# A change to a kernel

A Trainium2 kernel in raw Bass. Each change is traced through the code before it is run; then its result is given, and at the end why.

## The inputs

From the reference program:

~~~python
kernel_name = 'mk_flamingo_gated_d2_seqx_r8_1cfba3'
~~~

The reference program's inputs, by name, type and shape:

~~~text
x: float32 [8, 128, 128]
ctx_1024: float32 [8, 77, 128]
mask_BxSxS2_bk1: bool [8, 128, 77]
g_xattn: float32 [2]
g_ffn: float32 [2]
L0_xattn_W_merge: float32 [128, 128]
L0_xattn_b_merge: float32 [128]
L0_ffn_dw_kernel: float32 [128, 1, 3]
L0_ffn_dw_bias: float32 [128]
L0_ffn_pw_w: float32 [128, 128]
L0_ffn_pw_b: float32 [128]
L0_ffn_router_w: float32 [8, 128]
L0_ffn_router_b: float32 [8]
L0_ffn_expert_w: float32 [8, 128, 128]
L0_ffn_expert_b: float32 [8, 128]
L0_ffn_out_w: float32 [128, 128]
L0_ffn_out_b: float32 [128]
L0_ffn_norm_w: float32 [128]
L0_ffn_ff_down_w: float32 [32, 128]
L0_ffn_ff_down_b: float32 [32]
L0_ffn_ff_up_w: float32 [128, 32]
L0_ffn_ff_up_b: float32 [128]
L1_xattn_W_q: float32 [128, 128]
L1_xattn_b_q: float32 [128]
L1_xattn_W_k: float32 [128, 128]
L1_xattn_b_k: float32 [128]
L1_xattn_W_v: float32 [128, 128]
L1_xattn_b_v: float32 [128]
L1_ffn_router_w: float32 [64, 128]
L1_ffn_correction_bias: float32 [64]
L1_ffn_up_w: float32 [64, 128, 64]
L1_ffn_down_w: float32 [64, 64, 128]
L1_ffn_shared_up_w: float32 [128, 256]
L1_ffn_shared_down_w: float32 [256, 128]
~~~

## The kernel

This version passes the check below. Parts that the changes do not touch are left out, as marked.

~~~python
from contextlib import ExitStack
import concourse.bass as bass
from concourse import mybir
F32 = mybir.dt.float32
F32R = mybir.dt.float32r
U8 = mybir.dt.uint8
ALU = mybir.AluOpType
ACT = mybir.ActivationFunctionType
AX_X = mybir.AxisListType.X
P = 128
NEG_INF = -1e9
PAD = -3.0e38
PICKED = 3.0e38
IS_PICKED = 1.0e38
def columns(**widths):
    at, out = 0, {}
    for name, width in widths.items():
        out[name] = slice(at, at + width)
        at += width
    return out, at
def layout(D, E0, E1, HID, KD):
    cols = columns(merge_T=D, wk=D, wv=D, bk=1, wq_T=D, bq=1, pw_T=D, dwk=KD, dwb=1, pwb=1, r0_T=E0, outw_T=D,
                   ffd_T=HID, r1_T=E1)
    rows = columns(gates=4, b_merge=D, r0b=E0, out_b=D, norm_w=D, ff_up_b=D, b_v=D, r1b=E1)
    return cols, rows
def flamingo_kernel(nc, x, ctx_tok, ctx_T, mask, w_cols, w_rows, expert_T, expert_b, ff_up, up_w, down_w, out):
    L, B, D = x.shape
    LK = ctx_tok.shape[0]
    E0 = expert_T.shape[1] // D
    HID = ff_up.shape[0]
    E1, HI, SH = 64, 64, 256
    KD = 3
    (C, _), (R, NR) = layout(D, E0, E1, HID, KD)
    T = 4
    HALVES = B // T
    N = T * P
    G8 = 8
    EG = E1 // G8
    TOPG = 4
    GW = 512
    EPG = GW // HI
    JB = GW // P
    GROUPS = 1 + E1 * HI // GW
    SHARED_J = SH // P
    U = HALVES * JB
    SCALE = float(D) ** -0.5
    assert L == P and D == P and LK <= P and N == 512 and 2 * E1 == P
    assert (GROUPS - 3) % 2 == 0
    with ExitStack() as ctx:
        def sb(name, shape, dt=F32):
            return ctx.enter_context(nc.sbuf_tensor(name, shape, dt))
        def halves(name, shape, dt=F32):
            return [sb(f"{name}{h}", shape, dt) for h in range(HALVES)]
        early_r = sb("early_r", [P, 8 * N], F32R)
        taken = {"early_r": 0}
        def carve(arena, shape):
            size = 1
            for n in shape[1:]:
                size *= n
            at = taken[arena.name]
            taken[arena.name] = at + size
            assert at + size <= arena.shape[1]
            ap = arena[0:shape[0], at:at + size]
            if len(shape) == 3:
                ap = ap.rearrange("p (a b) -> p a b", b=shape[2])
            return ap
# ... lines 67 to 70 left out
        W = sb("W", [P, w_cols.shape[1]])
        rows = sb("rows", [P, NR])
# ... lines 73 to 76 left out
        NB = E0 * P + N
# ... lines 78 to 96 left out
        featT = halves("featT", [P, N])
        KT = halves("KT", [P, T * LK])
        WK = halves("WK", [P, T * LK])
        bqK = halves("bqK", [1, T * LK])
        V = halves("V", [LK, T, P])
# ... lines 102 to 106 left out
        G = halves("G", [LK, T, P])
# ... lines 108 to 111 left out
        y_hi = [carve(early_r, [P, N]) for _ in range(HALVES)]
        y_lo = [carve(early_r, [P, N]) for _ in range(HALVES)]
        lv = halves("lv", [P, T, 16])
        top = halves("top", [P, T, 32])
        mr = halves("mr", [P, T, 16])
        mid = halves("mid", [P, T])
        rw = halves("rw", [P, T, E0])
# ... lines 119 to 148 left out
        banks = [ctx.enter_context(nc.psum_tensor(f"bank{n}", [P, 512], F32)) for n in range(8)]
        z_bank, c_bank, acc_bank, T_bank = banks[0:2], banks[2:4], banks[4:6], banks[6:8]
        def F(p, n):
            return banks[4 * p + n]
        def tiles(ap):
            return ap.rearrange("p (t n) -> p t n", t=T)
        per = {
# ... lines 156 to 169 left out
        sems = {name: ctx.enter_context(nc.semaphore(name)) for name in per}
        def sem(name):
            return ctx.enter_context(nc.semaphore(name))
# ... lines 173 to 176 left out
        grows_ready, exp_rounded, exp_split, dve_chain = sem("grows_ready"), sem("exp_rounded"), sem("exp_split"), sem("dve_chain")
        ew_pool, ew_dve = sem("ew_pool"), sem("ew_dve")
# ... lines 179 to 182 left out
        def dve_chunks(n):
            return (n + DVE_SHARE // 2) // DVE_SHARE
        def wait_weighted(eng, n):
            if dve_chunks(n + 1) > dve_chunks(n):
                eng.wait_ge(ew_dve, dve_chunks(n + 1))
            else:
                eng.wait_ge(ew_pool, n + 1 - dve_chunks(n + 1))
        def ez_bank(p, c):
            return F(p, (0, 1, 3)[c % 3])
        def weight_chunk(engine, p, c):
            t, half = divmod(c, 2)
            return engine.tensor_tensor(
                ew[:, t % 2, half * 512:(half + 1) * 512].rearrange("p (e o) -> p e o", o=P),
                es[:, (p * 2 * T + c) % 3, :].rearrange("p (e o) -> p e o", o=P),
                rw[p][:, t, half * 4:half * 4 + 4].unsqueeze(2).broadcast_to([P, 4, P]), ALU.mult)
        def wait(eng, name, p, k=None):
            eng.wait_ge(sems[name], p * per[name] + (per[name] if k is None else k))
        def signal(instruction, name):
            instruction.then_inc(sems[name], 1)
        STAGES = 22
        DVE_SHARE = 4
        def run_stages(front):
            for k in range(STAGES):
                for p in range(HALVES):
                    front(k, p)
        def run_groups(eng, group):
            group(1, 1)
            with eng.Fori(0, (GROUPS - 3) // 2) as i:
                group(i * 2 + 2, 0)
                group(i * 2 + 3, 1)
            group(GROUPS - 1, 0)
        SHARED_UNITS = HALVES * SHARED_J
        AHEAD = 4
        def base(q):
            if isinstance(q, int):
                return SHARED_UNITS + (q - 1) * U if q else 0
            return q * U + (SHARED_UNITS - U)
        def later(n, k):
            return not isinstance(n, int) or n >= k
        def group_columns(q):
            if isinstance(q, int):
                at = SH + (q - 1) * GW if q else 0
                return slice(at, at + (GW if q else SH))
            return bass.ds(q * GW + (SH - GW), GW)
# ... lines 227 to 243 left out
        def _(pool):
# ... lines 245 to 252 left out
            pool.wait_ge(ident_ready, 1)
            nc.gpsimd.tensor_tensor(pick[:], ident[:, 0:E1], ident[:, E1:], ALU.add).then_inc(ident_ready, 1)
            nc.gpsimd.memset(neg_inf[:], NEG_INF).then_inc(consts_ready, 1)
            nc.gpsimd.memset(ones2f[:], 1.0).then_inc(consts_ready, 1)
            def power(n, p):
                wait(pool, f"ln_var{n}", p)
                signal(nc.gpsimd.tensor_tensor(rstd[p][:], veps[p][:], neg_half[:], ALU.pow), f"ln_rstd{n}")
            def first_weights(q):
                pool.wait_ge(up_loaded, 16)
                pool.wait_ge(down_loaded, 16)
                w = group_columns(q)
                n = w.stop - w.start
                for hi, lo, src, ready in ((wu_hi, wu_lo, up_sb, wu_ready), (wd_hi, wd_lo, down_sb, wd_ready)):
                    nc.gpsimd.tensor_copy(hi[q][:, 0:n], src[:, w]).then_inc(ready, 1)
                    pool.wait_ge(ready, q * 2 + 1)
                    nc.gpsimd.tensor_tensor(lo[q][:, 0:n], src[:, w], hi[q][:, 0:n].bitcast(F32),
                                            ALU.subtract).then_inc(ready, 1)
            def add_row(dst, src, n, name):
                signal(nc.gpsimd.tensor_tensor(dst, src, grows[:, n:n + 1, :].broadcast_to([P, T, P]), ALU.add), name)
            def front(k, p):
                if k == 0:
# ... lines 274 to 279 left out
                    else:
                        pool.wait_ge(gates_ready, 1)
                        for n, (name, gate) in enumerate((("b_merge", 0), ("ff_up_b", 2), ("b_v", 1))):
                            nc.gpsimd.tensor_scalar(grows[:, n, :], rows[:, R[name]], tg[:, gate:gate + 1], None,
                                                    ALU.mult).then_inc(grows_ready, 1)
                        pool.wait_ge(exp_rounded, 2)
                        nc.gpsimd.tensor_tensor(exp_lo[:], expT[:], exp_hi[:].bitcast(F32), ALU.subtract).then_inc(exp_split, 1)
                elif k == 2:
                    if p == 0:
# ... lines 289 to 291 left out
                elif k == 3:
                    if p == 0:
                        nc.gpsimd.tensor_tensor(eb2[:], eb2[:].bitcast(F32), neg_row1[:].broadcast_to([2, NB]),
                                                ALU.mult).then_inc(exp_split, 1)
                        pool.wait_ge(exp_split, 2)
                        nc.gpsimd.tensor_tensor(eb2[:], eb2[:].bitcast(F32), eb[:], ALU.add).then_inc(exp_split, 1)
                elif k == 5:
                    power(1, p)
# ... lines 300 to 302 left out
                elif k == 12:
                    wait(pool, "h_ready", p)
                    signal(nc.gpsimd.tensor_scalar(cv[p][:], hp[p][:], tg[:, 2:3], None, ALU.mult), "gh_ready")
                    wait(pool, "gh_ready", p)
                    signal(nc.gpsimd.tensor_tensor(xb[p][:], xb[p][:], cv[p][:], ALU.add), "x1h_ready")
                elif k == 9:
                    wait(pool, "rw_ready", p)
                    for c in range(2 * T):
                        n = p * 2 * T + c
# ... lines 312 to 326 left out
                elif k == 18:
                    power(4, p)
                    if p == 1:
                        first_weights(1)
                        nc.gpsimd.tensor_copy(sel[1][:].rearrange("p (e i) -> p e i", i=HI),
                                              pick[:, 0:EPG].unsqueeze(2).broadcast_to([P, EPG, HI])).then_inc(sel_ready, 1)
            def unit(n, r):
                pool.wait_ge(hid_done, n + 1)
                pool.wait_ge(squared, n + 1)
                if later(n, 4):
                    pool.wait_ge(down_done, n - 3)
                nc.gpsimd.tensor_tensor(hid_lo[r % 4][:], hid[r % 2][:], hid_hi[r % 4][:].bitcast(F32),
                                        ALU.subtract).then_inc(lo_done, 1)
            def group(q, parity):
                for r in range(U):
                    unit(base(q) + r, r)
            run_stages(front)
            for r in range(SHARED_UNITS):
                unit(r, r)
            run_groups(pool, group)
        @block.scalar
        def _(act):
            act.dma_start(rows[:], w_rows.broadcast_to([P, NR])).then_inc(rows_loaded, 16)
            act.dma_start(ctxT[:], ctx_T).then_inc(attn_w_loaded, 16)
            act.dma_start(mask_in[:], mask).then_inc(attn_w_loaded, 16)
            act.dma_start(expT[:], expert_T).then_inc(expT_loaded, 16)
            act.dma_start(eb[:], expert_b.broadcast_to([2, NB])).then_inc(expT_loaded, 16)
            act.wait_ge(rows_loaded, 16)
            nc.scalar.activation(tg[:], rows[:, R["gates"]], ACT.Tanh).then_inc(gates_ready, 1)
            def table(n, function):
                nc.scalar.activation(unused[:, n:n + 1], tg[:, 0:1], function)
            def expert_silu(p, c):
                n = p * 2 * T + c
                wait(act, "ez_done", p, c + 1)
                if n >= 3:
                    wait_weighted(act, n - 3)
                signal(nc.scalar.activation(es[:, n % 3, :], ez_bank(p, c)[:], ACT.Silu), "ez_silu")
            def front(k, p):
                if k == 1:
                    wait(act, "q_T", p)
                    signal(nc.scalar.copy(featT[p][:], F(p, 0)[:]), "qT_copied")
                    if p == 0:
                        act.wait_ge(expT_loaded, 32)
                        nc.scalar.copy(exp_hi[:], expT[:]).then_inc(exp_rounded, 1)
                        nc.scalar.copy(eb2[:], eb[:]).then_inc(exp_rounded, 1)
                elif k == 4:
                    wait(act, "kv_done", p)
                    signal(nc.scalar.activation(KT[p][:], F(p, 2)[:, 0:T * LK], ACT.Identity, bias=W[:, C["bk"]]), "kv_copied")
                    signal(nc.scalar.copy(V[p][:], tiles(F(p, 3)[0:LK, :])), "kv_copied")
                    if p == 1:
                        table(4, ACT.Silu)
# ... lines 378 to 380 left out
                        last = nc.scalar.activation(att[p][:, t, :], att[p][:, t, :], ACT.Exp, bias=nmx[p][:, t:t + 1],
                                                    accum_out=total[p][:, t:t + 1])
                    signal(last, "att_exp")
                elif k == 6:
                    wait(act, "wk_done", p)
                    signal(nc.scalar.copy(WK[p][:], F(p, 0)[:, 0:T * LK]), "wk_copied")
                    signal(nc.scalar.copy(bqK[p][:], F(p, 3)[0:1, 0:T * LK]), "wk_copied")
                elif k == 3:
                    wait(act, "G_done", p)
                    signal(nc.scalar.copy(G[p][:], tiles(F(p, 0)[0:LK, :])), "G_copied")
                elif k == 5:
                    wait(act, "u_T", p)
                    signal(nc.scalar.copy(ucv[p][:, :, KD - 1:], tiles(F(p, 2)[:])), "uT_copied")
                elif k == 7:
                    wait(act, "pw_done", p)
                    signal(nc.scalar.activation(featT[p][:], F(p, 1)[:], ACT.Silu, bias=W[:, C["pwb"]]), "pw_silu")
                    wait(act, "y_ready", p)
                    signal(nc.scalar.copy(y_hi[p][:], featT[p][:]), "y_rounded")
                elif k == 8:
                    expert_silu(0, p)
                    wait(act, "lmid_ready", p)
                    signal(nc.scalar.activation(rw[p][:], rw[p][:], ACT.Tanh), "ltanh")
                elif k == 9:
                    for c in range(0 if p else 2, 2 * T):
                        expert_silu(p, c)
                elif k == 10:
                    wait(act, "comb_T", p)
                    signal(nc.scalar.copy(featT[p][:], F(p, 2)[:]), "comb_copied")
                elif k == 11:
                    wait(act, "hp_done", p)
                    for t in range(T):
                        last = nc.scalar.activation(cv[p][:, t, :], F(p, 0)[:, t * P:(t + 1) * P], ACT.Square, scale=float(D) ** -0.5,
                                                    accum_out=total[p][:, t:t + 1])
                    signal(last, "ssq_ready")
                    if p == 1:
                        table(0, ACT.Gelu)
                elif k == 12:
                    wait(act, "h_T", p)
                    signal(nc.scalar.copy(featT[p][:], F(p, 1)[:]), "hT_copied")
                elif k == 13:
                    wait(act, "ffd_done", p)
                    signal(nc.scalar.activation(gl[p][:], F(p, 2)[0:HID, :], ACT.Gelu, bias=ffu[:, P:P + 1]), "gelu_ready")
                    if p == 1:
                        table(1, ACT.Exp)
                elif k == 15:
                    wait(act, "q2_T", p)
                    signal(nc.scalar.copy(featT[p][:], F(p, 1)[:]), "q2T_copied")
                elif k == 16:
                    wait(act, "max2_ready", p)
# ... lines 430 to 433 left out
                elif k == 17:
                    wait(act, "P_T", p)
                    signal(nc.scalar.copy(G[p][:], tiles(F(p, 1)[0:LK, :])), "PT_copied")
                    if p == 1:
                        table(2, ACT.Sigmoid)
                elif k == 18:
                    wait(act, "xf_T", p)
                    signal(nc.scalar.copy(featT[p][:], F(p, 1)[:]), "xfT_copied")
                    signal(nc.scalar.copy(x_hi[p][:], F(p, 1)[:]), "xf_rounded")
                elif k == 19:
                    wait(act, "logits1", p)
                    signal(nc.scalar.activation(sg[p][:], tiles(F(p, 0)[:, 0:T * E1]), ACT.Sigmoid), "sigmoid")
                    if p == 1:
                        table(3, ACT.Sqrt)
                        for h in range(HALVES):
                            wait(act, "x3_T", h)
                            signal(nc.scalar.copy(featT[h][:], F(h, 2)[:]), "x3T_copied")
                elif k == 20:
                    wait(act, "c_ready", p)
# ... lines 453 to 457 left out
            def rounded(n, r):
                act.wait_ge(u_done, n + 1)
                if later(n, 4):
                    act.wait_ge(down_done, n - 3)
                nc.scalar.activation(hid_hi[r % 4][:], u[r % 4][:], ACT.Square).then_inc(squared, 1)
            def positive(n, r):
                act.wait_ge(z_done, n + 1)
                act.wait_ge(u_done, n - 3)
                nc.scalar.activation(relu[r % 4][:], z_bank[r % 2][:], ACT.Relu).then_inc(relu_done, 1)
# ... lines 467 to 484 left out
            def shared():
                for r in range(SHARED_UNITS):
                    act.wait_ge(z_done, r + 1)
                    nc.scalar.activation(u[r % 4][:], z_bank[r % 2][:], ACT.Relu).then_inc(u_done, 1)
                    act.wait_ge(u_done, r + 1)
                    if r >= 2:
                        act.wait_ge(lo_done, r - 1)
                    nc.scalar.activation(hid[r % 2][:], u[r % 4][:], ACT.Square).then_inc(hid_done, 1)
                    rounded(r, r)
# ... lines 494 to 506 left out
        def _(dve):
            V_ = nc.vector
            chain = [0]
            def mark(instruction):
                chain[0] += 1
                instruction.then_inc(dve_chain, 1)
            def own():
                dve.wait_ge(dve_chain, chain[0])
            def link(instruction):
                mark(instruction)
                own()
            def residual(n, p):
                if n == 0:
                    dve.wait_ge(x_loaded[p], 16)
                    return
                if n == 1:
                    wait(dve, "Y_done", p)
                    wait(dve, "xb_ready", p)
                    signal(V_.scalar_tensor_tensor(xr[p][:], tiles(F(p, 1)[:]), tg[:, 0:1], xb[p][:], ALU.mult, ALU.add), "x1_ready")
                elif n == 3:
                    wait(dve, "ffu_done", p)
                    wait(dve, "x1h_ready", p)
                    signal(V_.scalar_tensor_tensor(xr[p][:], tiles(F(p, 0)[:]), tg[:, 2:3], xb[p][:], ALU.mult, ALU.add), "x2_ready")
                elif n == 4:
                    wait(dve, "H_done", p)
                    wait(dve, "x2b_ready", p)
                    for t in range(T):
                        last = V_.scalar_tensor_tensor(xr[p][:, t, :], F(p, 2)[:, t * P:(t + 1) * P], rs[p][:, t:t + 1],
                                                       xb[p][:, t, :], ALU.mult, ALU.add)
                    signal(last, "x3_ready")
            READY = {1: "x1_ready", 3: "x2_ready", 4: "x3_ready"}
            def stream(n, p):
                return x_in[:, p * T:(p + 1) * T, :] if n == 0 else xr[p]
            def stats(n, p, tiles_):
                for t in tiles_:
                    mark(V_.bn_stats(bn[p][:, t, :], stream(n, p)[:, t, :]))
                return chain[0]
            def aggregate(p):
                for t in range(T):
                    mark(V_.bn_aggr(mv[p][:, t, :], bn[p][:, t, :]))
                return chain[0]
            def variances(n):
# ... lines 549 to 553 left out
                dve.wait_ge(dve_chain, counted)
                counted = aggregate(0)
                if n:
                    wait(dve, READY[n], 1)
                stats(n, 1, range(1))
                dve.wait_ge(dve_chain, counted)
                signal(V_.tensor_scalar(veps[0][:], mv[0][:, :, 1], 1e-5, None, ALU.add), f"ln_var{n}")
                dve.wait_ge(dve_chain, stats(n, 1, range(1, T)))
                dve.wait_ge(dve_chain, aggregate(1))
                signal(V_.tensor_scalar(veps[1][:], mv[1][:, :, 1], 1e-5, None, ALU.add), f"ln_var{n}")
            def normalise(p, src, n, name):
                wait(dve, f"ln_rstd{n}", p)
                for t in range(T):
                    last = V_.tensor_scalar(tok[p][:, t, :], src[:, t, :], mv[p][:, t, 0:1], rstd[p][:, t:t + 1],
                                            ALU.subtract, ALU.mult)
                signal(last, name)
            def row(name):
                return rows[:, R[name]].unsqueeze(1).broadcast_to([P, T, P])
            def front(k, p):
                x_p = x_in[:, p * T:(p + 1) * T, :]
                if k == 0:
                    if p == 0:
                        variances(0)
                    normalise(p, x_p, 0, "q_ready")
                elif k == 1:
                    if p == 1:
                        dve.wait_ge(ident_ready, 3)
                        dve.wait_ge(consts_ready, 2 + 5 * HALVES)
                        mark(V_.tensor_copy(ident_r[:], ident[:]))
                        mark(V_.tensor_copy(ones2[:], ones2f[:]))
                elif k == 2:
                    wait(dve, "scores", p)
                    link(V_.tensor_scalar(att[p][:], tiles(F(p, 1)[:, 0:T * LK]), SCALE, None, ALU.mult))
                    link(V_.copy_predicated(att[p][:], mask_in[:, p * T:(p + 1) * T, :], neg_inf[:]))
                    link(V_.tensor_reduce(mx[p][:], att[p][:], AX_X, ALU.max))
                    signal(V_.tensor_scalar(nmx[p][:], mx[p][:], -1.0, None, ALU.mult), "max_ready")
                elif k == 3:
                    wait(dve, "att_exp", p)
                    link(V_.reciprocal(rs[p][:], total[p][:]))
                    signal(V_.tensor_tensor(att[p][:], att[p][:], rs[p][:].unsqueeze(2).broadcast_to([P, T, LK]), ALU.mult), "att_ready")
                elif k == 4 and p == 1:
                    variances(1)
                elif k == 5:
                    normalise(p, xr[p], 1, "u_ready")
                elif k == 6:
                    wait(dve, "uT_copied", p)
                    dwk = C["dwk"].start
                    dve.wait_ge(ffn_w_loaded, 32)
                    link(V_.tensor_scalar(cv[p][:], ucv[p][:, :, KD - 1:], W[:, dwk + KD - 1:dwk + KD], W[:, C["dwb"]], ALU.mult, ALU.add))
                    link(V_.scalar_tensor_tensor(cv[p][:], ucv[p][:, :, 1:1 + P], W[:, dwk + 1:dwk + 2], cv[p][:], ALU.mult, ALU.add))
                    signal(V_.scalar_tensor_tensor(cv[p][:], ucv[p][:, :, 0:P], W[:, dwk:dwk + 1], cv[p][:], ALU.mult, ALU.add), "conv_ready")
                elif k == 7:
                    wait(dve, "pw_silu", p)
                    signal(V_.tensor_tensor(tiles(featT[p][:]), tiles(featT[p][:]), ucv[p][:, :, KD - 1:], ALU.add), "y_ready")
                    wait(dve, "y_rounded", p)
                    signal(V_.tensor_tensor(y_lo[p][:], featT[p][:], y_hi[p][:].bitcast(F32), ALU.subtract), "y_split")
                elif k == 8:
                    wait(dve, "logits0", p)
                    link(V_.tensor_tensor(lv[p][:, :, 0:E0], tiles(F(p, 2)[:, 0:T * E0]),
                                          rows[:, R["r0b"]].unsqueeze(1).broadcast_to([P, T, E0]), ALU.add))
                    for t in range(T):
                        mark(V_.max(top[p][:, t, 0:8], lv[p][:, t, 0:E0]))
                    own()
                    link(V_.tensor_tensor(mid[p][:], top[p][:, :, 0], top[p][:, :, 1], ALU.add))
                    signal(V_.scalar_tensor_tensor(rw[p][:], mid[p][:].unsqueeze(2).broadcast_to([P, T, E0]), -0.5,
                                                   lv[p][:, :, 0:E0], ALU.mult, ALU.add), "lmid_ready")
                    for t in range(T):
                        mark(V_.match_replace(mr[p][:, t, :], top[p][:, t, :].rearrange("p (a b) -> p a b", b=8)[:, :, 0:2],
                                              lv[p][:, t, :], PICKED))
                    own()
                    wait(dve, "ltanh", p)
                    link(V_.tensor_scalar(rw[p][:], rw[p][:], 0.5, 0.5, ALU.mult, ALU.add))
                    signal(V_.scalar_tensor_tensor(rw[p][:], mr[p][:, :, 0:E0], IS_PICKED, rw[p][:], ALU.is_ge, ALU.mult), "rw_ready")
                elif k == 9:
                    for t in range(T):
                        for c in (2 * t, 2 * t + 1):
                            n = p * 2 * T + c
                            if dve_chunks(n + 1) > dve_chunks(n):
                                wait(dve, "ez_silu", p, c + 1)
                                if n >= 4:
                                    dve.wait_ge(sems["tile_summed"], n // 2 - 1)
                                weight_chunk(V_, p, c).then_inc(ew_dve, 1)
                        for n in (p * 2 * T + 2 * t, p * 2 * T + 2 * t + 1):
                            wait_weighted(dve, n)
                        signal(V_.tensor_reduce(tok[p][:, t, :], ew[:, t % 2, :].rearrange("p (e o) -> p o e", o=P), AX_X, ALU.add),
                               "tile_summed")
                elif k == 11:
                    wait(dve, "ssq_ready", p)
                    signal(V_.tensor_scalar(veps[p][:], total[p][:], 1e-6, None, ALU.add), "ln_var2")
                elif k == 12:
                    wait(dve, "ln_rstd2", p)
                    for t in range(T):
                        last = V_.scalar_tensor_tensor(hp[p][:, t, :], F(p, 0)[:, t * P:(t + 1) * P], rstd[p][:, t:t + 1], rows[:, R["norm_w"]],
                                                       ALU.mult, ALU.mult)
                    signal(last, "h_ready")
                elif k == 13 and p == 1:
                    variances(3)
                elif k == 14:
                    normalise(p, xr[p], 3, "q2_ready")
                elif k == 16:
                    wait(dve, "scores2", p)
                    link(V_.tensor_reduce(mx[p][:], tiles(F(p, 0)[:, 0:T * LK]), AX_X, ALU.max))
                    signal(V_.tensor_scalar(nmx[p][:], mx[p][:], -SCALE, None, ALU.mult), "max2_ready")
                elif k == 17:
                    wait(dve, "exp2", p)
                    link(V_.reciprocal(rs[p][:], total[p][:]))
                    link(V_.tensor_scalar(rs[p][:], rs[p][:], tg[:, 1:2], None, ALU.mult))
                    if p == 1:
                        variances(4)
                elif k == 18:
                    normalise(p, xr[p], 4, "xf_ready")
                elif k == 19:
                    wait(dve, "xf_rounded", p)
                    signal(V_.tensor_tensor(x_lo[p][:], F(p, 1)[:], x_hi[p][:].bitcast(F32), ALU.subtract), "x_split")
                elif k == 20 and p == 1:
                    route()
            def route():
                both = range(HALVES)
                for p in both:
                    wait(dve, "sigmoid", p)
                    link(V_.tensor_tensor(sfc[p][:], sg[p][:], rows[:, R["r1b"]].unsqueeze(1).broadcast_to([P, T, E1]), ALU.add))
                    width = T * E1
                    pairs = sfc[p][:].rearrange("p t (n b) -> p (t n) b", b=2)
                    best[p], second[p] = ko[p][:, 0:width // 2], ko[p][:, width // 2:width]
                    mark(V_.tensor_tensor(best[p], pairs[:, :, 0], pairs[:, :, 1], ALU.max))
                    mark(V_.tensor_tensor(second[p], pairs[:, :, 0], pairs[:, :, 1], ALU.min))
                at, width = T * E1, T * E1 // 2
                for _ in range(2):
                    half = width // 2
                    new = {}
                    for step in range(2):
                        own()
                        for p in both:
                            b = best[p].rearrange("p (n b) -> p n b", b=2)
                            c = second[p].rearrange("p (n b) -> p n b", b=2)
                            parts = [ko[p][:, at + i * half:at + (i + 1) * half] for i in range(4)]
                            if step == 0:
                                mark(V_.tensor_tensor(parts[0], b[:, :, 0], b[:, :, 1], ALU.max))
                                mark(V_.tensor_tensor(parts[1], b[:, :, 0], b[:, :, 1], ALU.min))
                                mark(V_.tensor_tensor(parts[2], c[:, :, 0], c[:, :, 1], ALU.max))
                            else:
                                mark(V_.tensor_tensor(parts[3], parts[1], parts[2], ALU.max))
                                new[p] = (parts[0], parts[3])
                    for p in both:
                        best[p], second[p] = new[p]
                    at, width = at + 4 * half, half
                own()
                for p in both:
                    mark(V_.tensor_tensor(gv[p][:, :, 0:G8], best[p].rearrange("p (t g) -> p t g", g=G8),
# ... lines 703 to 728 left out
                for p in both:
                    mark(V_.scalar_tensor_tensor(sc[p][:], sc[p][:], IS_PICKED, sg[p][:], ALU.is_ge, ALU.mult))
                own()
                for p in both:
                    mark(V_.tensor_reduce(total[p][:], sc[p][:], AX_X, ALU.add))
                own()
                for p in both:
                    mark(V_.tensor_scalar(total[p][:], total[p][:], 1e-20, None, ALU.add))
                own()
                for p in both:
                    mark(V_.reciprocal(rs[p][:], total[p][:]))
                own()
                for p in both:
                    signal(V_.scalar_tensor_tensor(sc[p][:], sc[p][:], 2.5, rs[p][:].unsqueeze(2).broadcast_to([P, T, E1]),
                                                   ALU.mult, ALU.mult), "c_ready")
                for p in both:
                    wait(dve, "sc_ready", p)
                    signal(V_.tensor_tensor(c_parts[p][:, :, E1:], sfc[p][:], c_parts[p][:, :, 0:E1].bitcast(F32), ALU.subtract),
                           "c_split")
            def rest(q, slot, hi, lo, src, ready):
                dve.wait_ge(ready, q * 2 + 1)
                V_.tensor_tensor(lo[slot][:], src[:, group_columns(q)], hi[slot][:].bitcast(F32), ALU.subtract).then_inc(ready, 1)
            def hidden(n, r):
                dve.wait_ge(u_done, n + 1)
                dve.wait_ge(lo_done, n - 1)
                V_.tensor_tensor(hid[r % 2][:], u[r % 4][:], u[r % 4][:], ALU.mult).then_inc(hid_done, 1)
            def group(q, parity):
                last = isinstance(q, int) and q + 1 == GROUPS
                for r in range(U):
                    n = base(q) + r
# ... lines 759 to 761 left out
                    dve.wait_ge(hid_done, n - 3)
                    V_.tensor_tensor(u[r % 4][:], relu[r % 4][:], c_bank[r % 2][:], ALU.mult).then_inc(u_done, 1)
                    if r > 0 or not (isinstance(q, int) and q == 1):
                        hidden(n - 1, r - 1)
                    if r == 3 and not last:
                        rest(q + 1, 1 - parity, wu_hi, wu_lo, up_sb, wu_ready)
                    if r == 6 and not last:
                        rest(q + 1, 1 - parity, wd_hi, wd_lo, down_sb, wd_ready)
            run_stages(front)
            run_groups(dve, group)
            hidden(base(GROUPS) - 1, U - 1)
            for p in range(HALVES):
                dve.wait_ge(down_done, base(GROUPS - 1) + (p + 1) * JB)
                wait(dve, "x3T_copied", p)
                signal(V_.scalar_tensor_tensor(x_out[p][:], acc_bank[p][:], tg[:, 3:4], featT[p][:], ALU.mult, ALU.add), "out_ready")
        @block.tensor
        def _(pe):
            mm = nc.tensor.matmul
            def transposes(dst, src, rows_=P):
                for t in range(T):
                    last = nc.tensor.transpose(dst[0:rows_, t * P:(t + 1) * P], src[:, t, :], ident[:])
                return last
            def split3(dst, a, b, start=True, stop=True):
                mm(dst, a[0], b[0], start=start, stop=False)
                mm(dst, a[0], b[1], start=False, stop=False)
                return mm(dst, a[1], b[0], start=False, stop=stop)
            def expert_chunk(p, c):
                t, half = divmod(c, 2)
                ts, cols = slice(t * P, (t + 1) * P), slice(half * 512, (half + 1) * 512)
                if c == 0:
                    pe.wait_ge(exp_split, 3)
                    wait(pe, "y_split", p)
                    wait(pe, "wk_copied", p)
                if c >= 3:
                    wait(pe, "ez_silu", p, c - 2)
                mm(ez_bank(p, c)[:], ones2[:], eb2[:, cols], start=True, stop=False)
                signal(split3(ez_bank(p, c)[:], (y_hi[p][:, ts], y_lo[p][:, ts]), (exp_hi[:, cols], exp_lo[:, cols]), start=False), "ez_done")
            def front(k, p):
                if k == 0:
                    if p == 0:
                        pe.wait_ge(ident_ready, 3)
                    wait(pe, "q_ready", p)
                    signal(transposes(F(p, 0), tok[p]), "q_T")
                elif k == 1:
                    if p == 0:
                        pe.wait_ge(attn_w_loaded, 64)
                    wait(pe, "qT_copied", p)
                    for t in range(T):
                        n = p * T + t
                        last = mm(F(p, 1)[:, t * LK:(t + 1) * LK], featT[p][:, t * P:(t + 1) * P], ctxT[:, n * LK:(n + 1) * LK],
                                  start=True, stop=True)
                    signal(last, "scores")
                elif k == 2:
                    kT = ctxT[:, p * T * LK:(p + 1) * T * LK]
                    mm(F(p, 2)[:, 0:T * LK], W[:, C["wk"]], kT, start=True, stop=True)
                    for t in range(T):
                        last = mm(F(p, 3)[0:LK, t * P:(t + 1) * P], kT[:, t * LK:(t + 1) * LK], W[:, C["wv"]], start=True, stop=True)
                    signal(last, "kv_done")
                elif k == 3:
                    wait(pe, "att_ready", p)
                    for t in range(T):
                        last = mm(F(p, 0)[0:LK, t * P:(t + 1) * P], att[p][:, t, :], W[:, C["merge_T"]], start=True, stop=True)
                    signal(last, "G_done")
                elif k == 4:
                    wait(pe, "G_copied", p)
                    for t in range(T):
                        last = mm(F(p, 1)[:, t * P:(t + 1) * P], ctx_in[:, p * T + t, :], G[p][:, t, :], start=True, stop=True)
                    signal(last, "Y_done")
                elif k == 5:
                    wait(pe, "u_ready", p)
                    wait(pe, "kv_copied", p)
                    signal(transposes(F(p, 2), tok[p]), "u_T")
                elif k == 6:
                    mm(F(p, 0)[:, 0:T * LK], W[:, C["wq_T"]], KT[p][:], start=True, stop=True)
                    signal(mm(F(p, 3)[0:1, 0:T * LK], W[:, C["bq"]], KT[p][:], start=True, stop=True), "wk_done")
                    wait(pe, "conv_ready", p)
                    signal(mm(F(p, 1)[:], W[:, C["pw_T"]], cv[p][:].rearrange("p t s -> p (t s)"), start=True, stop=True), "pw_done")
                elif k == 7:
                    wait(pe, "y_ready", p)
                    for t in range(T):
                        last = mm(F(p, 2)[:, t * E0:(t + 1) * E0], featT[p][:, t * P:(t + 1) * P], W[:, C["r0_T"]], start=True, stop=True)
                    signal(last, "logits0")
                    if p == 0:
                        expert_chunk(0, 0)
                elif k == 9:
                    for c in range(1 - p, 2 * T):
                        expert_chunk(p, c)
                elif k == 10:
                    wait(pe, "tile_summed", p)
                    signal(transposes(F(p, 2), tok[p]), "comb_T")
                    wait(pe, "ez_silu", p)
                    mm(F(p, 0)[:], ones2[:], eb2[:, E0 * P:], start=True, stop=False)
                    for t in range(T):
                        ts = slice(t * P, (t + 1) * P)
                        mm(F(p, 0)[:, ts], y_hi[p][:, ts], ident_r[:], start=False, stop=False)
                        mm(F(p, 0)[:, ts], y_lo[p][:, ts], ident_r[:], start=False, stop=False)
                    wait(pe, "comb_copied", p)
                    for t in range(T):
                        ts = slice(t * P, (t + 1) * P)
                        last = mm(F(p, 0)[:, ts], featT[p][:, ts], W[:, C["outw_T"]], start=False, stop=t == T - 1)
                    signal(last, "hp_done")
                elif k == 11:
                    wait(pe, "h_ready", p)
                    signal(transposes(F(p, 1), hp[p]), "h_T")
                elif k == 12:
                    wait(pe, "hT_copied", p)
                    signal(mm(F(p, 2)[0:HID, :], W[:, C["ffd_T"]], featT[p][:], start=True, stop=True), "ffd_done")
                elif k == 13:
                    wait(pe, "gelu_ready", p)
                    for t in range(T):
                        last = mm(F(p, 0)[:, t * P:(t + 1) * P], gl[p][:, t * P:(t + 1) * P], ffu[:, 0:P], start=True, stop=True)
                    signal(last, "ffu_done")
                elif k == 14:
                    if p == 0:
                        for h in range(HALVES):
                            wait(pe, "x2_ready", h)
                            mm(F(h, 0)[:, 0:T * LK], ones2f[0:1, :], bqK[h][:], start=True, stop=False)
                    wait(pe, "q2_ready", p)
                    signal(transposes(F(p, 1), tok[p]), "q2_T")
                elif k == 15:
                    wait(pe, "q2T_copied", p)
                    for t in range(T):
                        ks = slice(t * LK, (t + 1) * LK)
                        last = mm(F(p, 0)[:, ks], featT[p][:, t * P:(t + 1) * P], WK[p][:, ks], start=False, stop=t == T - 1)
                    signal(last, "scores2")
                elif k == 16:
                    wait(pe, "exp2", p)
                    signal(transposes(F(p, 1), att[p], LK), "P_T")
                elif k == 17:
                    wait(pe, "PT_copied", p)
                    for t in range(T):
                        last = mm(F(p, 2)[:, t * P:(t + 1) * P], G[p][:, t, :], V[p][:, t, :], start=True, stop=True)
                    signal(last, "H_done")
                elif k == 18:
                    wait(pe, "xf_ready", p)
                    signal(transposes(F(p, 1), tok[p]), "xf_T")
                elif k == 19:
                    wait(pe, "xfT_copied", p)
                    for t in range(T):
                        last = mm(F(p, 0)[:, t * E1:(t + 1) * E1], featT[p][:, t * P:(t + 1) * P], W[:, C["r1_T"]], start=True, stop=True)
                    signal(last, "logits1")
                    if p == 1:
# ... lines 904 to 908 left out
            LAG = 4
            def raise_unit(q, slot, r, blocks):
                p, j = divmod(r, blocks)
                n = base(q) + r
                js = slice(j * P, (j + 1) * P)
                if later(n, SHARED_UNITS + 2):
                    pe.wait_ge(relu_done, n - SHARED_UNITS - 1)
                elif n >= 2:
                    pe.wait_ge(u_done, n - 1)
                split3(z_bank[r % 2][:], (wu_hi[slot][:, js], wu_lo[slot][:, js]), (x_hi[p][:], x_lo[p][:])).then_inc(z_done, 1)
            def weights(q, slot, r):
                p, j = divmod(r, JB)
                n = base(q) + r
                if later(n, SHARED_UNITS + 2):
                    pe.wait_ge(u_done, n - 1)
                if isinstance(q, int) and q == 1 and j == 0:
                    wait(pe, "cT_ready", p)
                mm(c_bank[r % 2][:], sel[slot][:, j * P:(j + 1) * P], c_T[p][:], start=True, stop=True).then_inc(c_done, 1)
            def down(n, slot, r, blocks):
                p, j = divmod(r, blocks)
                pe.wait_ge(lo_done, n + 1)
                js = slice(j * P, (j + 1) * P)
                split3(acc_bank[p][:], (wd_hi[slot][:, js], wd_lo[slot][:, js]), (hid_hi[r % 4][:], hid_lo[r % 4][:]),
                       start=isinstance(n, int) and n < SHARED_UNITS and j == 0,
                       stop=isinstance(n, int) and n >= base(GROUPS - 1) and j == blocks - 1).then_inc(down_done, 1)
            def group(q, parity):
                first = isinstance(q, int) and q == 1
# ... lines 936 to 969 left out
def kernel(**inputs):
# ... lines 971 to 975 left out
    D = g["x"].shape[2]
    E0, E1 = g["L0_ffn_expert_w"].shape[0], g["L1_ffn_up_w"].shape[0]
    HID, KD = g["L0_ffn_ff_down_w"].shape[0], g["L0_ffn_dw_kernel"].shape[2]
    (C, _), (R, _) = layout(D, E0, E1, HID, KD)
# ... lines 980 to 991 left out
    HI = g["L1_ffn_up_w"].shape[2]
    B = g["x"].shape[0]
# ... lines 994 to 1008 left out
    for name in arrays:
        a = arrays[name] = _np.ascontiguousarray(arrays[name])
        args.append(nc.dram_tensor(name, a.shape, _mybir.dt.from_np(a.dtype), kind="ExternalInput").ap())
    out = nc.dram_tensor("out_T", (D, B * g["x"].shape[1]), _mybir.dt.float32, kind="ExternalOutput").ap()
# ... lines 1013 to 1016 left out
~~~

## The check

Each version is built for the chip and then run in the instruction-level simulator with its race detector on. The run must end, and the outputs must be finite and agree with the reference within bounds. A version can fail by a data race, a semaphore race, a deadlock, NaN or inf, wrong values, a read of memory that it has not written, or a refusal by the build. The simulator fills memory that was never written with NaN and refuses most reads of bytes that still belong to an earlier tile. The race detector takes semaphore waits and drains, with what follows from them, as order. Queue order serves between TensorE's matmuls and transposes, except in the row-tile case below; on another engine it does not order a compute instruction's write after an earlier compute instruction's read, whatever the distance. It also counts as data races, when nothing orders them, two engines on one PSUM bank and 32-partition quadrant, reads included; two matmuls from different row tiles of one tiling mode into one bank and quadrant; and two Pool instructions in which different Q7 cores both read or both write the same 16 partitions, the cores being counted from each operand's start partition. A wait on an engine's compute instruction covers its earlier compute instructions. Most reads of SBUF or PSUM bytes last written under another tensor's name are refused, padding included.

## Change 1, to the kernel above

~~~diff
--- before.py
+++ after.py
@@ -355,6 +355,9 @@
             nc.scalar.activation(tg[:], rows[:, R["gates"]], ACT.Tanh).then_inc(gates_ready, 1)
             def table(n, function):
                 nc.scalar.activation(unused[:, n:n + 1], tg[:, 0:1], function)
+            def tanh0(p):
+                wait(act, "lmid_ready", p)
+                signal(nc.scalar.activation(rw[p][:], rw[p][:], ACT.Tanh), "ltanh")
             def expert_silu(p, c):
                 n = p * 2 * T + c
                 wait(act, "ez_done", p, c + 1)
@@ -396,13 +399,14 @@
                     signal(nc.scalar.activation(featT[p][:], F(p, 1)[:], ACT.Silu, bias=W[:, C["pwb"]]), "pw_silu")
                     wait(act, "y_ready", p)
                     signal(nc.scalar.copy(y_hi[p][:], featT[p][:]), "y_rounded")
-                elif k == 8:
-                    expert_silu(0, p)
-                    wait(act, "lmid_ready", p)
-                    signal(nc.scalar.activation(rw[p][:], rw[p][:], ACT.Tanh), "ltanh")
+                elif k == 8 and p == 0:
+                    expert_silu(0, 0)
+                    tanh0(0)
                 elif k == 9:
-                    for c in range(0 if p else 2, 2 * T):
+                    for c in range(1 - p, 2 * T):
                         expert_silu(p, c)
+                        if p == 0 and c == 3:
+                            tanh0(1)
                 elif k == 10:
                     wait(act, "comb_T", p)
                     signal(nc.scalar.copy(featT[p][:], F(p, 2)[:]), "comb_copied")
@@ -569,6 +573,27 @@
                 signal(last, name)
             def row(name):
                 return rows[:, R[name]].unsqueeze(1).broadcast_to([P, T, P])
+            def y_rest(p):
+                wait(dve, "y_rounded", p)
+                signal(V_.tensor_tensor(y_lo[p][:], featT[p][:], y_hi[p][:].bitcast(F32), ALU.subtract), "y_split")
+            def top2_before(p):
+                wait(dve, "logits0", p)
+                link(V_.tensor_tensor(lv[p][:, :, 0:E0], tiles(F(p, 2)[:, 0:T * E0]),
+                                      rows[:, R["r0b"]].unsqueeze(1).broadcast_to([P, T, E0]), ALU.add))
+                for t in range(T):
+                    mark(V_.max(top[p][:, t, 0:8], lv[p][:, t, 0:E0]))
+                own()
+                link(V_.tensor_tensor(mid[p][:], top[p][:, :, 0], top[p][:, :, 1], ALU.add))
+                signal(V_.scalar_tensor_tensor(rw[p][:], mid[p][:].unsqueeze(2).broadcast_to([P, T, E0]), -0.5,
+                                               lv[p][:, :, 0:E0], ALU.mult, ALU.add), "lmid_ready")
+                for t in range(T):
+                    mark(V_.match_replace(mr[p][:, t, :], top[p][:, t, :].rearrange("p (a b) -> p a b", b=8)[:, :, 0:2],
+                                          lv[p][:, t, :], PICKED))
+                own()
+            def top2_after(p):
+                wait(dve, "ltanh", p)
+                link(V_.tensor_scalar(rw[p][:], rw[p][:], 0.5, 0.5, ALU.mult, ALU.add))
+                signal(V_.scalar_tensor_tensor(rw[p][:], mr[p][:, :, 0:E0], IS_PICKED, rw[p][:], ALU.is_ge, ALU.mult), "rw_ready")
             def front(k, p):
                 x_p = x_in[:, p * T:(p + 1) * T, :]
                 if k == 0:
@@ -605,26 +630,16 @@
                 elif k == 7:
                     wait(dve, "pw_silu", p)
                     signal(V_.tensor_tensor(tiles(featT[p][:]), tiles(featT[p][:]), ucv[p][:, :, KD - 1:], ALU.add), "y_ready")
-                    wait(dve, "y_rounded", p)
-                    signal(V_.tensor_tensor(y_lo[p][:], featT[p][:], y_hi[p][:].bitcast(F32), ALU.subtract), "y_split")
+                    if p == 0:
+                        y_rest(0)
                 elif k == 8:
-                    wait(dve, "logits0", p)
-                    link(V_.tensor_tensor(lv[p][:, :, 0:E0], tiles(F(p, 2)[:, 0:T * E0]),
-                                          rows[:, R["r0b"]].unsqueeze(1).broadcast_to([P, T, E0]), ALU.add))
-                    for t in range(T):
-                        mark(V_.max(top[p][:, t, 0:8], lv[p][:, t, 0:E0]))
-                    own()
-                    link(V_.tensor_tensor(mid[p][:], top[p][:, :, 0], top[p][:, :, 1], ALU.add))
-                    signal(V_.scalar_tensor_tensor(rw[p][:], mid[p][:].unsqueeze(2).broadcast_to([P, T, E0]), -0.5,
-                                                   lv[p][:, :, 0:E0], ALU.mult, ALU.add), "lmid_ready")
-                    for t in range(T):
-                        mark(V_.match_replace(mr[p][:, t, :], top[p][:, t, :].rearrange("p (a b) -> p a b", b=8)[:, :, 0:2],
-                                              lv[p][:, t, :], PICKED))
-                    own()
-                    wait(dve, "ltanh", p)
-                    link(V_.tensor_scalar(rw[p][:], rw[p][:], 0.5, 0.5, ALU.mult, ALU.add))
-                    signal(V_.scalar_tensor_tensor(rw[p][:], mr[p][:, :, 0:E0], IS_PICKED, rw[p][:], ALU.is_ge, ALU.mult), "rw_ready")
+                    if p == 0:
+                        top2_before(0)
+                        top2_after(0)
+                    else:
+                        y_rest(1)
                 elif k == 9:
+                    wait(dve, "rw_ready", p)
                     for t in range(T):
                         for c in (2 * t, 2 * t + 1):
                             n = p * 2 * T + c
@@ -637,6 +652,10 @@
                             wait_weighted(dve, n)
                         signal(V_.tensor_reduce(tok[p][:, t, :], ew[:, t % 2, :].rearrange("p (e o) -> p o e", o=P), AX_X, ALU.add),
                                "tile_summed")
+                        if p == 0 and t == 0:
+                            top2_before(1)
+                        if p == 0 and t == 1:
+                            top2_after(1)
                 elif k == 11:
                     wait(dve, "ssq_ready", p)
                     signal(V_.tensor_scalar(veps[p][:], total[p][:], 1e-6, None, ALU.add), "ln_var2")
@@ -785,6 +804,11 @@
                 mm(dst, a[0], b[0], start=start, stop=False)
                 mm(dst, a[0], b[1], start=False, stop=False)
                 return mm(dst, a[1], b[0], start=False, stop=stop)
+            def logits0(p):
+                wait(pe, "y_ready", p)
+                for t in range(T):
+                    last = mm(F(p, 2)[:, t * E0:(t + 1) * E0], featT[p][:, t * P:(t + 1) * P], W[:, C["r0_T"]], start=True, stop=True)
+                signal(last, "logits0")
             def expert_chunk(p, c):
                 t, half = divmod(c, 2)
                 ts, cols = slice(t * P, (t + 1) * P), slice(half * 512, (half + 1) * 512)
@@ -836,16 +860,14 @@
                     signal(mm(F(p, 3)[0:1, 0:T * LK], W[:, C["bq"]], KT[p][:], start=True, stop=True), "wk_done")
                     wait(pe, "conv_ready", p)
                     signal(mm(F(p, 1)[:], W[:, C["pw_T"]], cv[p][:].rearrange("p t s -> p (t s)"), start=True, stop=True), "pw_done")
-                elif k == 7:
-                    wait(pe, "y_ready", p)
-                    for t in range(T):
-                        last = mm(F(p, 2)[:, t * E0:(t + 1) * E0], featT[p][:, t * P:(t + 1) * P], W[:, C["r0_T"]], start=True, stop=True)
-                    signal(last, "logits0")
-                    if p == 0:
-                        expert_chunk(0, 0)
+                elif k == 7 and p == 0:
+                    logits0(0)
+                    expert_chunk(0, 0)
                 elif k == 9:
                     for c in range(1 - p, 2 * T):
                         expert_chunk(p, c)
+                        if p == 0 and c == 2:
+                            logits0(1)
                 elif k == 10:
                     wait(pe, "tile_summed", p)
                     signal(transposes(F(p, 2), tok[p]), "comb_T")
~~~

### Trace

1. The diff, hunk by hunk.
 - ACT: new `tanh0(p)` (waits `lmid_ready`, Tanh in place on `rw[p]`, signals `ltanh`).
 - ACT stages: k=8 runs only for p=0 (`expert_silu(0, 0)`, `tanh0(0)`). k=9 runs `range(1 - p, 2 * T)`, with `tanh0(1)` after p=0, c=3.
 - DVE: new `y_rest`, `top2_before`, `top2_after`, which touch `y_lo`, `lv`, `top`, `mid`, `rw`, `mr`, bank F(p,2) and the semaphores `y_split`, `lmid_ready`, `rw_ready`, `dve_chain`.
 - DVE stages: `y_rest(1)` moves to k=8, p=1. k=9 opens with `wait(dve, "rw_ready", p)`. Half 1's `top2_before` follows tile t=0 of p=0 and its `top2_after` follows t=1.
 - PE: new `logits0(p)`. k=7 runs only for p=0; `logits0(1)` follows chunk c=2 of k=9, p=0, and touches F(1,2).

2. ACT chunk coverage. The old `expert_silu(0, p)` at k=8 has chunk p as its second argument, so it did chunks 0 and 1 of half 0, and k=9 resumed at 2. The new code does chunk 0 at k=8, then p=0 does 1..7 and p=1 does 0..7. That is 16 chunks in the order n=0..15, each signalling `ez_silu` once. PE does chunk 0 at k=7, then 1..7, then 0..7. The counts agree, and every `ez_done` wait of c+1 has its increment.

3. Who weights which chunk? `dve_chunks(n) = (n + 2) // 4` gives 0,0,1,1,1,1,2 for n=0..6, so DVE takes n=1, 5, 9, 13 and Pool takes the others. `wait_weighted(0)` is `ew_pool >= 1`; `wait_weighted(1)` is `ew_dve >= 1`; n=2 and n=3 are `ew_pool >= 2` and `>= 3`. The diff changes none of this. Part of Pool's k=9 loop is left out; its first line waits on `rw_ready`.

4. Can the front of half 0 start? DVE k=7, p=0 signals `y_ready`, then `y_rest(0)` waits for ACT's `y_rounded` and signals `y_split`. PE then does `logits0(0)` and `expert_chunk(0, 0)`, whose `y_split` wait is met. DVE k=7, p=1 needs `pw_silu` of half 1, which ACT issues at k=7, p=1 after PE's k=6. ACT k=7, p=1 then needs `y_ready` of half 1, which DVE signals in that same stage before moving on. DVE k=8, p=0 gets `logits0`, signals `lmid_ready`=1, and waits `ltanh`; ACT reaches `tanh0(0)` after chunk 0's `ez_done`. `rw_ready` follows. No cycle appears here.

5. Does the interleaving at k=9, p=0 close a cycle?
 - PE: c=1 and c=2 have no `ez_silu` wait; `logits0(1)` waits `y_ready` of half 1, already signalled at DVE k=7. Then c=3 waits `ez_silu >= 1`.
 - DVE: t=0 waits `ez_silu >= 2` (ACT c=0, 1), weights n=1, waits Pool's chunk 0, reduces. Then `top2_before(1)` waits `logits0` of half 1, issued by PE after c=2, and signals `lmid_ready`.
 - ACT: c=1, c=2, then c=3 (n=3) waits `ew_pool >= 1`; Pool's chunk 0 needs only half 0's `rw` and silu among the printed conditions. Then `tanh0(1)` waits the `lmid_ready` above.
 - DVE: t=1 waits `ew_pool >= 3`, needing silu 2 and 3, both before `tanh0(1)`. Then `top2_after(1)` waits `ltanh`, which ACT issues before c=4.
 The placement after c=3 is late enough: t=1 needs nothing of chunk 4, and `tanh0(1)` needs nothing of t=1.

6. Middle and last trips. n=5: DVE waits `ez_silu >= 6` and `tile_summed >= 1` (5//2-1); t=0 was summed before `top2_before(1)`. PE's c=5 waits `ez_silu >= 3`. For n=15, ACT waits `wait_weighted(12)`; chunk 12 is Pool's, at 13 - dve_chunks(13) = 13 - 3 = 10. Pool's k=9, p=1 waits half 1's `rw_ready`, signalled inside DVE k=9, p=0, with no dependence on Pool's second half. DVE's own new wait at p=1 is behind that increment in its own queue. Nothing hangs.

7. Bank F(1,2): is PE's later write of logits safe? The earlier content is the u transpose, which ACT copies as `uT_copied`; DVE waits that at k=6 and PE's `logits0(1)` waits the later `y_ready`. DVE reads F(1,2) after the `logits0` semaphore. The PSUM page of the Trainium skill says guarding is needed by bank and quadrant; while DVE reads F(1,2), PE's chunks of half 0 use F(0,0), F(0,1), F(0,3). Half 1's chunks use F(1,0), F(1,1), F(1,3), so never bank 2. The next writer of F(1,2), `comb_T` of half 1, waits all of half 1's `tile_summed`, which DVE signals after the read. Ordered.

8. Banks whose order leaned on the moved `logits0(1)`. F(0,0), F(0,3): `wk_copied` is still waited at c==0. F(0,1): ACT's `pw_silu` read precedes `y_ready` and `y_split` of half 0, waited before c=1. F(1,1): `y_ready` of half 1 is now waited by PE before `expert_chunk(1, 1)`, and `y_split` at `expert_chunk(1, 0)` covers it again. F(1,0) and F(1,3) have `wk_copied` at p=1. All remain ordered.

9. `rw[1]`. DVE writes it in `top2_before(1)`, ACT waits `lmid_ready` and rewrites it, DVE waits `ltanh` and rewrites twice with a `link` between, then signals `rw_ready`. Pool reads after `rw_ready`. DVE's `weight_chunk` reads after the new `wait(dve, "rw_ready", p)`. This wait matters at p=0: half 0's last `rw` write used to be followed by half 1's long chain of waits. The VectorE page of the Trainium skill says the DRAIN does not make a same-engine read-after-write safe, and the added wait supplies the semaphore.

10. `own()` in the middle of k=9. `chain[0]` counts marks in emission order, and `top2_before(1)` is emitted once, so its target equals the marks already issued. `lv`, `top`, `mid`, `mr` are per half, so half 0's unfinished work shares none of them. `match_replace` is covered by the final `own()` before `mr` is read. The pads of `lv` and `top` have the k=1 wait `2 + 5 * HALVES`; the memsets themselves are not all printed and not changed.

11. `featT[1]`, `y_hi[1]`, `y_lo[1]`. `y_rest(1)` waits `y_rounded`; it reads after ACT's copy, writes `y_lo[1]`, and PE's half 1 waits `y_split`. `logits0(1)` reads `featT[1]` later than before. The next writer is ACT's copy after `comb_T` of half 1, which lies behind PE's logits in queue and behind `tile_summed` from DVE. PE order suffices: the TensorE page says matmuls complete in program order.

12. `tok[0]` is written at t=0 without half 1's `logits0` wait ahead of it. Is PE's u transpose still a possible reader? DVE's wait on `logits0` of half 0 follows both k=5 transposes in PE order, so it is covered. Half 1's tiles are behind the same wait. For `ew` and `es`, the silu, `ew_pool`, `ew_dve` and `tile_summed` waits are unchanged.

13. Semaphore meanings: `logits0`, `lmid_ready`, `ltanh`, `rw_ready`, `y_split` each have one issuing engine and keep half 0 before half 1, so no threshold can be met by the wrong half. Operands and engines are unchanged; no memory is added. The helper `logits0` shadows no variable in the printed lines, since semaphores are looked up by string.

14. Weighing: no fault was found. The riskiest new access is DVE's read of `rw` in `weight_chunk` soon after its own write, closed by `wait(dve, "rw_ready", p)`; the riskiest new wait is `tanh0(1)`, closed by `top2_before(1)` standing after t=0, ahead of any need for chunk 4. The remaining doubt lies in Pool's left-out lines. The forecast is a pass.

Verdict before the run: it passes the check (chance of passing: 93 in 100).

### Result

The version passed the check.

## Why change 1 passed

A near version failed with a data race:

~~~text
RaceCondition: Single-core race (core 0)
READ(rw0) without proper synchronization with prior op WRITE(rw0) which is DVE instruction #90, but this READ is only synchronized with DVE instructions through #89.
Prior Instruction I-1034 : DVE TensorScalarPtr wait:S[dve_chain]>=57 out=[dt.float32@rw0_set:[[32, 128], [1, 32]]] in=[dt.float32@mr0_set:[[64, 128], [16, 4], [1, 8]], 100000000000000000000000000000000000000, dt.float32@rw0_set:[[32, 128], [1, 32]]] op0=AluOpType.is_ge reverse0=False op1=AluOpType.mult reverse1=False apply_transpose=False is_tensor_scalar_addr=False is_scalar_tensor_tensor=True is_tensor_tensor_scan=False negate_second_output=False  update:S[rw_ready]++1
[cut]
~~~

From that version to this one:

~~~diff
--- before.py
+++ after.py
@@ -640,4 +640,5 @@
                         y_rest(1)
                 elif k == 9:
+                    wait(dve, "rw_ready", p)
                     for t in range(T):
                         for c in (2 * t, 2 * t + 1):
~~~

The easiest break is DVE's read of `rw[0]` at k=9. Half 0's last write, in `top2_after(0)`, signals only `rw_ready`; no `own()` follows it before k=9. At k=8, p=1 only `y_rest(1)` remains, since `top2_before(1)` now comes after t=0. The first read is `weight_chunk(V_, p, c)` at n=1, before `wait_weighted` could bring order through Pool. `wait(dve, "rw_ready", p)` makes DVE wait for that write.

The near version lacks only this line. Its message names write #90, the `TensorScalarPtr` that updates `rw_ready`, and says the read of `rw0` is synchronized only through #89. The cut message hides the reader; likely it is the n=1 weighting.

In the kernel before the change, half 1's `link` and `own()` calls at k=8 followed that write and covered it. At p=1 `tile_summed` already gives order: n=9 waits for 9 // 2 - 1 = 3 sums, and the third follows `top2_after(1)`.

The deciding rule is the check's, that semaphore waits and drains give order, shown by the message. The VectorE page agrees that the DRAIN does not make a same-engine read-after-write safe. The interleaving also ends: `top2_before(1)` needs only `logits0(1)`, issued after PE's c=2, and `tanh0(1)` precedes chunk 4. No chip run is shown.

The trace in hindsight. The forecast was right. Step 9 decided it: it named the new wait, said that half 1's chain used to stand there, and cited the VectorE page. The near version's message confirms that reason. Steps 5 and 6 closed the possible hang.

Steps 3, 5 and 6 rested partly on Pool's left-out k=9 lines, and step 10 on memsets not all printed. The pass settles both doubts for the simulator: Pool's unseen lines neither hang nor race here, and the pads of `lv` and `top` cause no refused read or NaN.

To carry over. When a reordering moves other work from between a VectorE write and a later VectorE read of the same buffer, check whether the moved `own()` calls were what ordered that pair, and find the semaphore wait that now does.
